# A change to a kernel

A Trainium2 kernel in raw Bass. Each change is traced through the code before it is run; then its result is given, and at the end why.

## The inputs

The reference program's inputs, by name, type and shape:

~~~text
x: float32 [8, 256, 512]
ctx_512: float32 [8, 256, 128]
L0_attn_W_qkv: float32 [512, 4096]
L0_attn_W_z: float32 [512, 2048]
L0_attn_W_b: float32 [512, 16]
L0_attn_W_a: float32 [512, 16]
L0_attn_conv_w: float32 [4096, 4]
L0_attn_dt_bias: float32 [16]
L0_attn_A_log: float32 [16]
L0_attn_norm_weight: float32 [128]
L0_attn_W_out: float32 [2048, 512]
L0_xattn_Wc: float32 [512, 512]
L0_xattn_bc: float32 [512]
L0_ffn_w_gate: float32 [2048, 512]
L0_ffn_w_up: float32 [2048, 512]
L0_ffn_w_down: float32 [512, 2048]
~~~

## The kernel

This version passes the check below. Parts that the changes do not touch are left out, as marked.

~~~python
from contextlib import ExitStack
import concourse.bass as bass
from concourse import mybir
F32 = mybir.dt.float32
F32R = mybir.dt.float32r
F16 = mybir.dt.float16
BF16 = mybir.dt.bfloat16
F8 = mybir.dt.float8e4
I32 = mybir.dt.int32
ALU = mybir.AluOpType
ACT = mybir.ActivationFunctionType
AX_X = mybir.AxisListType.X
P = 128
B, T, D = 8, 256, 512
KT = D // P
TT = B * T // P
HK, HV, DK = 8, 16, 128
PAIRS = B // 2
STEPS = HK * PAIRS
W_COLS = 6 * P
TAPS = 4
LEVELS = 6
H = P // 2
HALVES = (slice(0, H), slice(H, P))
LN_EPS = 1e-5
EPS = 1e-6
MAX_DECAY = 1e4
def bcast(ap, dim, n):
    u = ap.unsqueeze(dim)
    shape = list(u.shape)
    shape[dim] = n
    return u.to_broadcast(shape)
# ... lines 33 to 39 left out
def prepare(nc, ctx, ident, neg_half, x, W_b, W_a, conv_w, dt_bias, A_log, norm_weight):
    sh = Shared()
    def keep(name, shape, dt):
        return ctx.enter_context(nc.sbuf_tensor(name, shape, dt))
    sh.ident, sh.neg_half = ident, neg_half
    sh.ident16 = keep("ident16", [P, P], F16)
    sh.ones = keep("ones", [P, P], F32)
    sh.mask_ge = keep("mask_ge", [P, P], F32)
    sh.mask_gt = keep("mask_gt", [P, P], F32)
    sh.mask_lt = keep("mask_lt", [P, P], F32)
    sh.ones_r = keep("ones_r", [P, P], F32R)
    sh.mask_lt_r = keep("mask_lt_r", [P, P], F32R)
    sh.join_mask = keep("join_mask", [P, LEVELS, H], F16)
    sh.xn_hi = keep("xn_hi", [P, KT, B * T], F32R)
    sh.xn_lo = keep("xn_lo", [P, KT, B * T], F32R)
    sh.conv_half = keep("conv_half", [P, 4 * HK, TAPS], F32)
    sh.norm_half = keep("norm_half", [P, 1], F32)
    sh.gates = keep("gates", [P, 2 * (STEPS + 1), 16], F32)
    with ExitStack() as st:
        def sb(name, shape, dt):
            return st.enter_context(nc.sbuf_tensor(name, shape, dt))
        def ps(name, shape, dt):
            return st.enter_context(nc.psum_tensor(name, shape, dt))
        def sem(name):
            return st.enter_context(nc.semaphore(name))
# ... lines 65 to 337 left out
def delta_rule(nc, sh, W_qkv, W_z, out_t):
    with ExitStack() as st:
        def sb(name, shape, dt):
# ... lines 341 to 376 stand in the diff
        kk_off = [sb(f"kk_off{s}", [P, P], F32) for s in S]
        qk_off = [sb(f"qk_off{s}", [P, P], F32) for s in S]
        a_t = [sb(f"a_t{s}", [P, 4, P], F32) for s in S]
        ia_t = [sb(f"ia_t{s}", [P, 4, P], F32) for s in S]
# ... lines 381 to 386 stand in the diff
        i_less_r = [sb(f"i_less_r{s}", [P, 4, H], F16) for s in S]
        squared = [sb(f"squared{s}", [P, 4, P], F32) for s in S]
        inv_r = [sb(f"inv_r{s}", [P, 4, P], F32R) for s in S]
        v_r = [sb(f"v_r{s}", [P, 2, P], F32R) for s in S]
# ... lines 391 to 393 left out
        o = [sb(f"o{s}", [P, 4, P], F32) for s in S]
        w_decayed, o_off = kk_diag, qk_diag
# ... lines 396 to 402 stand in the diff
        bank_b = [st.enter_context(nc.psum_tensor(f"bank_b{s}", [P, 4, P], F32)) for s in S]
        bank_c = [st.enter_context(nc.psum_tensor(f"bank_c{s}", [P, 4, P], F32)) for s in S]
        w_in = [sem(f"w_in{i}") for i in range(RAW)]
        w_hi_done, w_lo_done = sem("w_hi_done"), sem("w_lo_done")
        proj_ps = sem("proj_ps")
# ... lines 408 to 417 stand in the diff
            return bank[:, 0:2, :].rearrange("p a (h c) -> p (a h) c", h=2)
        kk_ps, qk_ps, d_ps, mask_done = two("kk_ps"), two("qk_ps"), two("d_ps"), two("mask_done")
        kk_done, qk_done, kk_off_done, qk_off_done = two("kk_done"), two("qk_done"), two("kk_off_done"), two("qk_off_done")
        decay_done, a_done, half_done, ia_done = two("decay_done"), two("a_done"), two("half_done"), two("ia_done")
        low_done, quarter_go = two("low_done"), sem("quarter_go")
        v_ps, v_done, x0_done, t0_ps = two("v_ps"), two("v_done"), two("x0_done"), two("t0_ps")
        r_ps, r_done, x_ps, x_done, t_ps, t_done = (two("r_ps"), two("r_done"), two("x_ps"), two("x_done"), two("t_ps"),
                                                    two("t_done"))
        w_ps, w0_done, aw_ps, res_done, w_done = two("w_ps"), two("w0_done"), two("aw_ps"), two("res_done"), two("w_done")
# ... lines 427 to 434 stand in the diff
                for j in range(RAW):
                    sp.dma_start(w_raw[j][:, :, :], W_qkv.rearrange("(k p) c -> p k c", p=P)[
                        :, :, HK * DK * j:HK * DK * j + P]).then_inc(w_in[j], 16)
                for s in S:
# ... lines 439 to 445 stand in the diff
                    act.sem_inc(o0_done[s], FIRST)
                act.sem_inc(z_th_done, FIRST)
            @zero.gpsimd
# ... lines 449 to 468 stand in the diff
            def _(sp):
                def load_tile(g, ahead, to, j):
                    src, width, at = ((W_qkv, P, 0), (W_qkv, P, HK * DK), (W_qkv, 2 * P, 2 * HK * DK),
# ... lines 472 to 498 left out
            def _(pe):
                def project(n, g, p, first, last):
                    tok = bass.ds(N2 * p, N2)
                    for part in range(first, last):
# ... lines 503 to 512 left out
                        out = proj[j % 2][:, :]
                        pe.matmul(out, w_lo[:, k, cols], sh.xn_hi[:, k, tok], start=(k == 0), stop=False)
                        pe.matmul(out, w_hi[:, k, cols], sh.xn_lo[:, k, tok], start=False, stop=False)
# ... lines 516 to 544 stand in the diff
                        pe.wait_ge(kk_off_done[s], n + 1)
                        pe.wait_ge(silu_done, 3 * n + 1)
                        for hb in range(4):
                            k, e = hb // 2, hb % 2
                            at = T * s + P * k
# ... lines 550 to 560 left out
                def level_r(n, l):
                    for s in S:
                        pe.wait_ge(t_done[s], LEVELS * n + l + 1)
                        if l == LEVELS - 1:
                            pe.wait_ge(low_done[s], n + 1)
                        pe.sem_inc(quarter_go, 1)
                        for hb in range(4):
                            if l == LEVELS - 1:
                                last = pe.matmul(folded(bank_c[s])[H:, hb, :], a_low[s][0:H, hb, :], inv[s][0:H, hb, :],
                                                 start=True, stop=True)
                            else:
                                for rows in HALVES:
                                    last = pe.matmul(folded(bank_c[s])[rows, hb, :], a_half[s][rows, hb, :],
                                                     inv[s][rows, hb, :], start=True, stop=True)
                        last.then_inc(r_ps[s], 1)
                def level_x(n, l):
# ... lines 577 to 637 left out
                def sums_of_squares(n):
                    pe.wait_ge(sq_done, n + 1)
                    pe.wait_ge(proj_ev, TILES * n + 5)
                    for c in range(8):
# ... lines 642 to 652 stand in the diff
                        if projects:
                            pe.wait_ge(proj_ev, TILES * n + s + 1)
                        for e in range(2):
                            for k in range(2):
                                last = pe.transpose(proj[s][:, (2 * e + k) * P:(2 * e + k + 1) * P], o[s][:, 2 * k + e, :],
                                                    sh.ident[:, :])
                        last.then_inc(ot_ps[s], 1)
                def step(n, g, p):
                    projects = p is not None
                    def parts(first, last):
                        if projects:
                            project(n, g, p, first, last)
# ... lines 665 to 679 stand in the diff
                    for s in S:
                        solve(n, 0, s)
                    parts(19, 20)
# ... lines 683 to 690 left out
                        outputs(n, 0, s)
                        between(n, s)
# ... lines 693 to 710 stand in the diff
                step(STEPS, None, None)
                to_channels(STEPS + 1, False)
            @block.scalar
            def _(act):
                def tile_copy(n, j):
                    act.wait_ge(proj_ps, TILES * n + j + 1)
                    src = proj[j % 2][:, :]
                    if j < 4:
                        by_batch = src.rearrange("p (b t) -> p b t", b=2)
                        act.wait_ge(conv, CONVS * n + FIRST)
                        act.activation(conv_in[:, j, :, TAPS - 1:], by_batch, ACT.Copy)
                        act.wait_ge(*((qk_ps[1], n + 1) if j < 2 else (v_ps[1], n + 1)))
                        act.activation(qkv[:, j, :].rearrange("p (b t) -> p b t", b=2), by_batch, ACT.Copy,
                                       scale=taps[:, j, TAPS - 1:]).then_inc(proj_ev, 1)
                    else:
                        act.wait_ge(z_done, n + 1 + FIRST)
                        act.activation(z_raw[:, j - 4, :], src, ACT.Copy).then_inc(proj_ev, 1)
# ... lines 728 to 733 stand in the diff
                        act.wait_ge(o1_done[s], n + FIRST)
                        for hb in range(4):
# ... lines 736 to 749 stand in the diff
                        act.activation(kk_off[s][:, :], bank_a[s][:, 1, :], ACT.Copy).then_inc(kk_off_done[s], 1)
                    for s in S:
                        act.wait_ge(t0_ps[s], n + 1)
                        act.activation(inv[s][:, :, :].rearrange("p h c -> p (h c)"),
                                       bank_c[s][:, 0, :].bitcast(F16), ACT.Copy).then_inc(t_done[s], 1)
                    if project:
                        tile_copy(n, 0)
# ... lines 757 to 771 stand in the diff
                                act.wait_ge(t_ps[s], (LEVELS - 1) * n + l + 1)
                                act.activation(inv[s][:, :, :], folded(bank_b[s]), ACT.Copy).then_inc(t_done[s], 1)
                        for s in S:
# ... lines 775 to 777 left out
                            elif l == LEVELS - 2:
                                for rows in HALVES:
                                    act.activation(inv_r[s][rows, :, rows], folded(bank_a[s])[rows, :, :], ACT.Copy)
                                act.activation(inv_t[s][H:, :, :], folded(bank_a[s])[H:, :, :], ACT.Copy).then_inc(x_done[s], 1)
# ... lines 782 to 796 stand in the diff
                            act.activation(w[s][:, 2 * k:2 * k + 2, :], bank_c[s][:, 0:2, :],
                                           ACT.Copy).then_inc(w0_done[s], 1)
                    w_copy(0)
                    if project:
# ... lines 801 to 806 stand in the diff
                        act.wait_ge(v2_done[s], n + 1)
                        act.activation(v_r[s][:, :, :], v[s][:, 2:4, :], ACT.Copy).then_inc(vr_done[s], 1)
# ... lines 809 to 815 stand in the diff
                        tile_copy(n, 5)
                        act.wait_ge(proj_ev, TILES * n + TILES)
                        act.activation(z_th[:, :, :], z_raw[:, :, :], ACT.Tanh, scale=0.5).then_inc(z_th_done, 1)
# ... lines 819 to 834 stand in the diff
                def tap(n, j, k):
                    at = 2 * k + j if j < 2 else CONVS // 4 * j + k
                    out = qkv[:, j, :].rearrange("p (b t) -> p b t", b=2)
                    if k == 0:
                        dve.wait_ge(proj_ev, TILES * n + j + 1)
                    else:
                        dve.wait_ge(conv, CONVS * n + (at - 1 if j < 2 else at) + FIRST)
                    dve.scalar_tensor_tensor(out=out, in0=conv_in[:, j, :, k:k + T], scalar=taps[:, j, k:k + 1], in1=out,
                                             op0=ALU.mult, op1=ALU.add).then_inc(conv, 1)
                def silu(n, i):
                    tiles, places = (slice(2, 4), slice(0, 2)) if i == 0 else (slice(i - 1, i), slice(i - 1, i))
                    dve.wait_ge(th_done, 2 * n + (1 if i == 0 else 2))
                    dve.scalar_tensor_tensor(out=qkv[:, tiles, :], in0=th[:, places, :], scalar=1.0, in1=qkv[:, tiles, :],
                                             op0=ALU.add, op1=ALU.mult).then_inc(silu_done, 1)
                def split(j, count):
                    dve.wait_ge(w_hi_done, count)
# ... lines 851 to 871 stand in the diff
                        dve.wait_ge(z_done, n + FIRST)
                        dve.wait_ge(out_dma[s], 16 * (n + FIRST))
                        dve.scalar_tensor_tensor(out=o_out[s][:, :, :], in0=proj[s][:, :].rearrange("p (e t) -> p e t", e=2),
                                                 scalar=sh.norm_half[:, 0:1], in1=z_silu[:, :, T * s:T * s + T],
                                                 op0=ALU.mult, op1=ALU.mult).then_inc(out_done[s], 1)
                def z_gate(n):
                    dve.wait_ge(z_th_done, n + FIRST)
                    for s in S:
# ... lines 880 to 897 stand in the diff
                                          ALU.mult).then_inc(kk_done[s], 1)
# ... lines 899 to 920 left out
                    def attention(s):
                        dve.wait_ge(qk_done[s], n + 1)
                        for hb in range(4):
# ... lines 924 to 931 stand in the diff
                            if l == LEVELS - 1:
                                dve.tensor_scalar(i_less_r[s][H:, :, :], folded(bank_c[s])[H:, :, :], -1.0, None,
                                                  ALU.mult).then_inc(r_done[s], 1)
# ... lines 935 to 957 stand in the diff
                            dve.tensor_tensor(resid[s][:, 0:2, :], v[s][:, 2 * k:2 * k + 2, :], bank_b[s][:, 0:2, :],
                                              ALU.subtract).then_inc(res_done[s], 1)
# ... lines 960 to 970 left out
                    if next_g is not None:
                        split(2, TILES * next_g + 3)
                    for s in S:
# ... lines 974 to 1052 stand in the diff
                        pool.wait_ge(a_done[s], n + 1)
# ... lines 1054 to 1074 stand in the diff
                step(STEPS, False)
                normalise(STEPS + 1)
        clear_semaphores(nc, w_in[0], out_dma[1])
def attend(nc, ident, neg_half, x, ctx_in, out_t, W_out, Wc, bc, w_gate, w_up, w_down, x2_dram, xq_dram, wq_dram):
# ... lines 1079 to 1088 left out
    RAW = 3
    CHUNKS = 6
    with ExitStack() as st:
        def sb(name, shape, dt):
            return st.enter_context(nc.sbuf_tensor(name, shape, dt))
        def sem(name):
            return st.enter_context(nc.semaphore(name))
        def two(name):
            return [sem(f"{name}{u}") for u in U]
# ... lines 1098 to 1155 left out
        k_zero, ctx_k_in, ctx_v_in, rep_done, k_ps, k_done = (sem("k_zero"), sem("ctx_k_in"), sem("ctx_v_in"),
# ... lines 1157 to 1178 left out
        with nc.Block() as block:
            @block.sync
            def _(sp):
# ... lines 1182 to 1199 left out
                def load_chunk(b, i):
                    if not isinstance(b, int) or b > 0 or i >= RAW:
                        sp.wait_ge(wq_scaled, CHUNKS * b + i - RAW + 1)
                    place = wq_raw[i % RAW]
# ... lines 1204 to 1299 left out
            def _(pe):
                PIECES = 4 * KE // 2
                def project(b, first, last):
# ... lines 1303 to 1375 left out
                AHEAD = KE // 2
                def step(b, before, after, further):
                    done = AHEAD
# ... lines 1379 to 1432 left out
            def _(act):
                def split(b, u, e):
                    act.wait_ge(o_in[e], 16 * (2 * b + u + 1))
                    act.wait_ge(*((y_ps[1 - u], b + u) if e else (o_used, 2 * b + u)))
                    act.activation(o_hi[e][:, :, :], o_raw[e][:, :, :], ACT.Copy).then_inc(o_hi_done[e], 1)
# ... lines 1438 to 1542 left out
            def _(dve):
                def split(b, u, e):
                    dve.wait_ge(o_hi_done[e], 2 * b + u + 1)
                    dve.tensor_tensor(o_lo[e][:, :, :], o_raw[e][:, :, :], o_hi[e][:, :, :].bitcast(F32),
                                      ALU.subtract).then_inc(o_lo_done[e], 1)
# ... lines 1548 to 1739 left out
            def _(pool):
                pool.memset(k_blocks[:, :, :, :], 0.0).then_inc(k_zero, 1)
                def scale(b, u):
# ... lines 1743 to 1785 left out
                def step(b, before, after):
                    chunk(b, 0)
                    chunk(b, 1)
                    for u in U:
                        bias(b, u)
                    chunk(b, 2)
                    if after:
                        scale(b + 1, 0)
                    if before:
                        for u in U:
                            token_rstd(b - 1, u)
                    chunk(b, 3)
                    if before:
                        for u in U:
                            scale_tokens(b - 1, u)
                    if after:
                        scale(b + 1, 1)
                    chunk(b, 4)
                    if before:
                        for u in U:
                            quantise_tokens(b - 1, u)
                    chunk(b, 5)
# ... lines 1808 to 1822 left out
def feed_forward(nc, ident_f32, x2_dram, xq_dram, wq_dram, out):
# ... lines 1824 to 1827 left out
    HALF = KI // 2
# ... lines 1829 to 1832 left out
    with ExitStack() as st:
        def sb(name, shape, dt):
            return st.enter_context(nc.sbuf_tensor(name, shape, dt))
        def sem(name):
            return st.enter_context(nc.semaphore(name))
        def two(name):
            return [sem(f"{name}{u}") for u in U]
        ident = sb("ident_b", [P, P], BF16)
# ... lines 1841 to 1865 left out
        g_ps, silu_done, in_done = sem("g_ps"), sem("gsilu_done"), sem("in_done")
        i_blocks, i8_done, iq_done = sem("i_blocks"), [two(f"i8_done{u}") for u in U], sem("iq_done")
        iq_ps, iqt_done = two("iq_ps"), two("iqt_done")
        d_ps, y_done = sem("dn_ps"), sem("y_done")
# ... lines 1870 to 2111 left out
        ident = always.enter_context(nc.sbuf_tensor("ident", [P, P], F32))
        neg_half = always.enter_context(nc.sbuf_tensor("neg_half", [P, 8], F32))
# ... lines 2114 to 2134 left out
    for i, (shape, dtype) in enumerate(_OUTS):
# ... lines 2136 to 2140 left out
~~~

## The check

Each version is built for the chip and then run in the instruction-level simulator with its race detector on. The run must end, and the outputs must be finite and agree with the reference within bounds. A version can fail by a data race, a semaphore race, a deadlock, NaN or inf, wrong values, a read of memory that it has not written, or a refusal by the build. The simulator fills memory that was never written with NaN and refuses most reads of bytes that still belong to an earlier tile.

## Change 1, to the kernel above

~~~diff
--- before.py
+++ after.py
@@ -341,36 +341,31 @@
             return st.enter_context(nc.sbuf_tensor(name, shape, dt))
         def sem(name):
             return st.enter_context(nc.semaphore(name))
-        def over(address, name, shape, dt):
-            return nc.alloc_sbuf_tensor_at(name, shape, dt, offset=address)
-        def place():
-            return -(-nc.sbuf_base // 32) * 32
         N2 = 2 * T
         S = range(2)
         TILES = W_COLS // P
         RAW = 3
         CONVS = 4 * (TAPS - 1)
         FIRST = 1
+        LATE = 4
         w_raw = [sb(f"w_raw{i}", [P, KT, P], F32) for i in range(RAW)]
         w_hi = sb("w_hi", [P, KT, W_COLS], F32R)
         w_lo = sb("w_lo", [P, KT, W_COLS], F32R)
         taps = sb("taps", [P, 4, TAPS], F32)
         conv_in = sb("conv_in", [P, 4, 2, T + TAPS - 1], F32)
         qkv = sb("qkv", [P, 4, N2], F32)
-        th_at = place()
         th = sb("th", [P, 2, N2], F32)
-        diag = over(th_at, "diag", [P, 2, 4, P], F32R)
         z_raw = sb("z_raw", [P, 2, N2], F32)
         z_th = sb("z_th", [P, 2, N2], F32)
         z_silu = sb("z_silu", [P, 2, N2], F32)
-        k_unit = sb("k_unit", [P, N2], F32)
         sumsq = sb("sumsq", [P, 8], F32)
-        r_norm = sb("r_norm", [P, 8], F32)
-        r_hi = sb("r_hi", [P, 4], F32R)
-        r_lo = sb("r_lo", [P, 4], F32)
-        gate = sb("gate", [P, 2, 8], F32)
-        q_scale = sb("q_scale", [P, 2, 4], F32)
-        q_last = sb("q_last", [P, 2, 4], F32)
+        k_inv = sb("k_inv", [P, 4], F32)
+        k_len = sb("k_len", [P, 4], F32)
+        pos_half = sb("pos_half", [P, 4], F32)
+        gate = sb("gate", [P, 2, 4], F32)
+        gate_off = sb("gate_off", [P, 2, 4], F32)
+        q_eps = sb("q_eps", [P, 4], F32)
+        q_eps_last = sb("q_eps_last", [P, 4], F32)
         decay = [sb(f"decay{s}", [P, 4, P], F32) for s in S]
         kk_diag = [sb(f"kk_diag{s}", [P, 2, P], F32) for s in S]
         qk_diag = [sb(f"qk_diag{s}", [P, 2, P], F32) for s in S]
@@ -381,6 +376,7 @@
         attn_t = [sb(f"attn_t{s}", [P, 4, P], F32) for s in S]
         a_half = [sb(f"a_half{s}", [P, 4, H], F16) for s in S]
         a_low = [sb(f"a_low{s}", [P, 4, H], F16) for s in S]
+        g_cols = sb("g_cols", [P, 2, 8], F32)
         g_mask = [sb(f"g_mask{s}", [P, 2, 4, P], F32R) for s in S]
         inv_t = [sb(f"inv_t{s}", [P, 4, H], F16) for s in S]
         inv = [sb(f"inv{s}", [P, 4, H], F16) for s in S]
@@ -396,7 +392,6 @@
         o_out = [sb(f"o_out{s}", [P, 2, T], F32) for s in S]
         o_ss = [sb(f"o_ss{s}", [P, 4], F32) for s in S]
         o_var = [sb(f"o_var{s}", [P, 4], F32) for s in S]
-        o_pow = [sb(f"o_pow{s}", [P, 4], F32) for s in S]
         o_scale = [sb(f"o_scale{s}", [P, 4], F32) for s in S]
         proj = [st.enter_context(nc.psum_tensor(f"proj{i}", [P, N2], F32)) for i in range(2)]
         bank_a = [st.enter_context(nc.psum_tensor(f"bank_a{s}", [P, 4, P], F32)) for s in S]
@@ -408,10 +403,10 @@
         proj_ev = sem("proj_ev")
         conv = sem("conv")
         th_done, silu_done = sem("th_done"), sem("silu_done")
-        sq_done, ss_ps, ss_done, rn_done = sem("sq_done"), sem("ss_ps"), sem("ss_done"), sem("rn_done")
-        r_split, diag_done, rk_ps, k_done = sem("r_split"), sem("diag_done"), sem("rk_ps"), sem("k_done")
+        sq_done, ss_ps, ss_done, len_done = sem("sq_done"), sem("ss_ps"), sem("ss_done"), sem("len_done")
+        inv_done, eps_done = sem("inv_done"), sem("eps_done")
         z_th_done, z_done = sem("z_th_done"), sem("z_done")
-        gate_done = sem("gate_done")
+        gate_done, cols_done = sem("gate_done"), sem("cols_done")
         def two(name):
             return [sem(f"{name}{s}") for s in S]
         def folded(bank):
@@ -427,8 +422,7 @@
         wd_done, yz_ps, v2_done, vr_done, off_done = (two("wd_done"), two("yz_ps"), two("v2_done"), two("vr_done"),
                                                       two("off_done"))
         o_ps, o0_done, o1_done, oss_done, ovar = two("o_ps"), two("o0_done"), two("o1_done"), two("oss_done"), two("ovar")
-        opow, oscale, on_done, ot_ps, out_done, out_dma = (two("opow"), two("oscale"), two("on_done"), two("ot_ps"),
-                                                           two("out_done"), two("out_dma"))
+        opow, on_done, ot_ps, out_done, out_dma = two("opow"), two("on_done"), two("ot_ps"), two("out_done"), two("out_dma")
         with nc.Block() as zero:
             @zero.sync
             def _(sp):
@@ -439,7 +433,7 @@
                     sp.sem_inc(out_dma[s], 16 * FIRST)
             @zero.tensor
             def _(pe):
-                pe.sem_inc(rk_ps, FIRST)
+                pe.sem_inc(ss_ps, FIRST)
             @zero.scalar
             def _(act):
                 for s in S:
@@ -449,20 +443,24 @@
             def _(pool):
                 pool.memset(qkv[:, :, :], 0.0)
                 pool.memset(z_silu[:, :, :], 0.0)
-                pool.memset(k_unit[:, :], 0.0)
-                pool.memset(r_norm[:, :], 0.0)
+                pool.memset(k_len[:, :], 1.0)
+                pool.memset(pos_half[:, :], 0.5)
                 for s in S:
                     pool.memset(o[s][:, :, :], 0.0)
                     pool.memset(inv_r[s][:, :, :].bitcast(F32), 0.0)
-                for done in (z_done, *ia_done):
+                for done in (z_done, len_done, *ia_done):
                     pool.sem_inc(done, FIRST)
             @zero.vector
             def _(dve):
                 dve.memset(conv_in[:, :, :, :], 0.0)
                 for z in (z_raw, z_th):
                     dve.memset(z[:, :, :], 0.0)
-                dve.memset(q_scale[:, :, :], 0.0)
-                for done in (conv, k_done, *o1_done, *res_done):
+                dve.memset(gate[:, :, :], 0.0)
+                dve.memset(gate_off[:, :, :], 0.0)
+                dve.memset(q_eps[:, :], 1.0)
+                dve.memset(q_eps_last[:, :], 1.0)
+                dve.memset(g_cols[:, :, :], 0.0)
+                for done in (conv, *o1_done, *res_done):
                     dve.sem_inc(done, FIRST)
         with nc.Block() as block:
             @block.sync
@@ -516,29 +514,29 @@
                         product = pe.matmul(out, w_hi[:, k, cols], sh.xn_hi[:, k, tok], start=False, stop=(k == KT - 1))
                         if k == KT - 1:
                             product.then_inc(proj_ps, 1)
-                def decay_sums(n):
-                    pe.wait_ge(k_done, n + FIRST)
-                    for s in S:
-                        if s == 1:
+                def decay_sums(n, squares_read):
+                    if squares_read is not None:
+                        pe.wait_ge(ss_done, squares_read)
+                    for s in S:
+                        if s == 1 and squares_read is not None:
                             pe.wait_ge(proj_ev, TILES * n)
-                        pe.wait_ge(mask_done[s], 2 * n + 2)
+                        pe.wait_ge(mask_done[s], n + 1)
                         pe.matmul(proj[s][:, :], sh.mask_lt_r[:, :], g_mask[s][:, 1, :, :], start=True, stop=False)
                         pe.matmul(proj[s][:, :], sh.mask_lt_r[:, :], g_mask[s][:, 0, :, :], start=False,
                                   stop=True).then_inc(d_ps[s], 1)
                 def scores(n):
-                    pe.wait_ge(k_done, n + FIRST)
+                    k = qkv[:, 1, :]
                     blocks = [(slice(T * s, T * s + P), slice(T * s + P, T * s + T), slice(T * s, T * s + T)) for s in S]
                     for s in S:
                         b0, b1, both = blocks[s]
                         pe.wait_ge(o0_done[s], n + FIRST)
-                        pe.matmul(bank_a[s][:, 0:2, :], k_unit[:, b0], k_unit[:, both], start=True, stop=True)
-                        pe.matmul(bank_a[s][:, 2, :], k_unit[:, b1], k_unit[:, b1], start=True,
-                                  stop=True).then_inc(kk_ps[s], 1)
+                        pe.matmul(bank_a[s][:, 0:2, :], k[:, b0], k[:, both], start=True, stop=True)
+                        pe.matmul(bank_a[s][:, 2, :], k[:, b1], k[:, b1], start=True, stop=True).then_inc(kk_ps[s], 1)
                     for s in S:
                         b0, b1, both = blocks[s]
                         pe.wait_ge(res_done[s], 2 * n + FIRST)
-                        pe.matmul(bank_b[s][:, 0:2, :], k_unit[:, b0], qkv[:, 0, both], start=True, stop=True)
-                        pe.matmul(bank_b[s][:, 2, :], k_unit[:, b1], qkv[:, 0, b1], start=True,
+                        pe.matmul(bank_b[s][:, 0:2, :], k[:, b0], qkv[:, 0, both], start=True, stop=True)
+                        pe.matmul(bank_b[s][:, 2, :], k[:, b1], qkv[:, 0, b1], start=True,
                                   stop=True).then_inc(qk_ps[s], 1)
                 def values(n):
                     for s in S:
@@ -642,11 +640,6 @@
                         last = pe.matmul(proj[0][:, c:c + 1], th[:, c // 4, P * (c % 4):P * (c % 4) + P], sh.ones[:, 0:1],
                                          start=True, stop=True)
                     last.then_inc(ss_ps, 1)
-                def spread_norms(n):
-                    for i in range(2):
-                        pe.wait_ge(diag_done, 2 * n + i + 1)
-                        last = pe.matmul(proj[0][:, :], sh.ones_r[:, :], diag[:, i, :, :], start=(i == 0), stop=(i == 1))
-                    last.then_inc(rk_ps, 1)
                 def to_channels(n, projects):
                     for s in S:
                         pe.wait_ge(on_done[s], n + 1)
@@ -665,15 +658,19 @@
                     scores(n)
                     parts(0, 2)
                     first_inverse(n, 0)
-                    parts(2, 5)
+                    parts(2, 4)
                     first_inverse(n, 1)
-                    parts(5, 8)
+                    parts(4, 6)
                     values(n)
-                    for l in range(LEVELS):
-                        at, after_r, after_x = ((8, 0, 0), (8, 1, 1), (10, 1, 1), (12, 1, 1), (14, 1, 1), (16, 2, 1))[l]
+                    level_r(n, 0)
+                    parts(6, 7)
+                    level_x(n, 0)
+                    parts(7, 8)
+                    level_r(n, 1)
+                    to_channels(n, projects)
+                    level_x(n, 1)
+                    for l, (at, after_r, after_x) in enumerate(((8, 1, 1), (10, 1, 2), (13, 1, 2), (16, 2, 1)), 2):
                         level_r(n, l)
-                        if l == 0:
-                            to_channels(n, projects)
                         parts(at, at + after_r)
                         level_x(n, l)
                         parts(at + after_r, at + after_r + after_x)
@@ -693,18 +690,16 @@
                     parts(21, 23)
                     for s in S:
                         solve(n, 1, s)
-                    if projects:
-                        spread_norms(n)
                     for s in S:
                         residual(n, 1, s)
                     parts(23, 24)
                     for s in S:
                         correct(n, 1, s)
                     if projects:
-                        decay_sums(n + 1)
+                        decay_sums(n + 1, n + 1)
                     for s in S:
                         outputs(n, 1, s)
-                decay_sums(0)
+                decay_sums(0, None)
                 with pe.Fori(0, HK) as g:
                     with pe.Fori(0, PAIRS) as p:
                         step(PAIRS * g + p, g, p)
@@ -728,6 +723,16 @@
                 def split(g, j):
                     act.wait_ge(w_in[j % RAW], 16 * (TILES // RAW * g + j // RAW + 1))
                     act.activation(w_hi[:, :, P * j:P * j + P], w_raw[j % RAW][:, :, :], ACT.Copy).then_inc(w_hi_done, 1)
+                def mask_gates(n, copied):
+                    for s in S:
+                        if copied is not None:
+                            act.wait_ge(cols_done, copied)
+                            act.wait_ge(d_ps[s], copied)
+                        for i in range(2):
+                            for hb in range(4):
+                                last = act.activation(g_mask[s][:, i, hb, :], sh.mask_ge[:, :], ACT.Copy,
+                                                      scale=g_cols[:, s, 4 * i + hb:4 * i + hb + 1])
+                        last.then_inc(mask_done[s], 1)
                 def squares(n):
                     for s in S:
                         act.wait_ge(o0_done[s], n + FIRST)
@@ -736,14 +741,14 @@
                             last = act.activation(squared[s][:, hb, :], o[s][:, hb, :], ACT.Square,
                                                   accum_out=o_ss[s][:, hb:hb + 1])
                         last.then_inc(oss_done[s], 1)
-                def step(n, project, next_g):
+                def step(n, project, this_g, next_g):
                     for s in S:
                         act.wait_ge(d_ps[s], n + 1)
                         act.activation(decay[s][:, :, :], proj[s][:, :].rearrange("p (h t) -> p h t", h=4),
                                        ACT.Exp).then_inc(decay_done[s], 1)
                     squares(n)
                     act.wait_ge(conv, CONVS * n + FIRST)
-                    act.wait_ge(rk_ps, n + FIRST)
+                    act.wait_ge(ss_ps, n + FIRST)
                     act.activation(th[:, :, :], qkv[:, 2:4, :], ACT.Tanh).then_inc(th_done, 1)
                     for s in S:
                         act.wait_ge(kk_done[s], n + 1)
@@ -757,15 +762,14 @@
                     for s in S:
                         act.wait_ge(qk_done[s], n + 1)
                         act.activation(qk_off[s][:, :], bank_b[s][:, 1, :], ACT.Copy).then_inc(qk_off_done[s], 1)
+                    act.wait_ge(len_done, n + FIRST)
                     for s in S:
                         act.wait_ge(v_ps[s], n + 1)
-                        act.activation(v_r[s][:, :, :], bank_a[s][:, 0:2, :], ACT.Copy)
-                        act.activation(v[s][:, :, :], bank_a[s][:, :, :], ACT.Copy).then_inc(v_done[s], 1)
-                    for s in S:
-                        act.wait_ge(a_done[s], n + 1)
-                        act.activation(a_low[s][0:H, :, :], a_t[s][0:H, :, H:], ACT.Copy).then_inc(low_done[s], 1)
-                    if project:
-                        tile_copy(n, 1)
+                        act.activation(v_r[s][:, :, :], bank_a[s][:, 0:2, :], ACT.Copy, scale=k_len[:, 2 * s:2 * s + 1])
+                        for k in range(2):
+                            last = act.activation(v[s][:, 2 * k:2 * k + 2, :], bank_a[s][:, 2 * k:2 * k + 2, :], ACT.Copy,
+                                                  scale=k_len[:, 2 * s + k:2 * s + k + 1])
+                        last.then_inc(v_done[s], 1)
                     for l in range(LEVELS):
                         for s in S:
                             if l < LEVELS - 1:
@@ -782,15 +786,23 @@
                             else:
                                 act.activation(inv_r[s][0:H, :, H:], folded(bank_a[s])[0:H, :, :],
                                                ACT.Copy).then_inc(x_done[s], 1)
+                        if l == 0:
+                            for s in S:
+                                act.wait_ge(a_done[s], n + 1)
+                                act.activation(a_low[s][0:H, :, :], a_t[s][0:H, :, H:], ACT.Copy).then_inc(low_done[s], 1)
                         if project:
-                            if l in (2, 4):
+                            if l in (1, 3):
                                 tile_copy(n, 1 + l // 2)
                             if l == 3:
                                 act.wait_ge(conv, CONVS * n + CONVS // 2 + FIRST)
                                 act.wait_ge(silu_done, 3 * n + 1)
                                 act.activation(th[:, :, :], qkv[:, 0:2, :], ACT.Tanh).then_inc(th_done, 1)
-                            if next_g is not None and l in (0, 1, 5):
-                                split(next_g, l if l < 2 else 2)
+                            if l == 5:
+                                tile_copy(n, 3)
+                            if this_g is not None and l in (0, 1):
+                                split(this_g, 4 + l)
+                            if next_g is not None and l in (1, 2, 5):
+                                split(next_g, l - 1 if l < 5 else 2)
                     def w_copy(k):
                         for s in S:
                             act.wait_ge(w_ps[s], 4 * n + 2 * k + 1)
@@ -801,6 +813,7 @@
                         act.wait_ge(silu_done, 3 * n + 3)
                         act.activation(th[:, :, :], qkv[:, 0:2, :], ACT.Square).then_inc(sq_done, 1)
                         tile_copy(n, 4)
+                        mask_gates(n + 1, n + 1)
                         if next_g is not None:
                             split(next_g, 3)
                     for s in S:
@@ -809,7 +822,7 @@
                     for s in S:
                         for e in range(2):
                             last = act.activation(o_off[s][:, e, :], bank_b[s][:, 2 + e, :], ACT.Copy,
-                                                  scale=gate[:, s, 4 + e:5 + e])
+                                                  scale=gate_off[:, s, e:e + 1])
                         last.then_inc(off_done[s], 1)
                     w_copy(1)
                     if project:
@@ -819,16 +832,15 @@
                     for s in S:
                         act.wait_ge(o_ps[s], 2 * n + 1)
                         act.activation(o[s][:, 0:2, :], bank_a[s][:, 0:2, :], ACT.Copy).then_inc(o0_done[s], 1)
-                    if next_g is not None:
-                        for j in (4, 5):
-                            split(next_g, j)
-                for j in range(TILES):
+                for j in range(LATE):
                     split(0, j)
+                mask_gates(0, None)
                 with act.Fori(0, HK) as g:
-                    with act.Fori(0, PAIRS - 1) as p:
-                        step(PAIRS * g + p, True, None)
-                    step(PAIRS * g + PAIRS - 1, True, g + 1)
-                step(STEPS, False, None)
+                    step(PAIRS * g, True, g, None)
+                    with act.Fori(1, PAIRS - 1) as p:
+                        step(PAIRS * g + p, True, None, None)
+                    step(PAIRS * g + PAIRS - 1, True, None, g + 1)
+                step(STEPS, False, None, None)
                 squares(STEPS + 1)
             @block.vector
             def _(dve):
@@ -851,21 +863,13 @@
                     cols = slice(P * j, P * j + P)
                     dve.tensor_tensor(w_lo[:, :, cols], w_raw[j % RAW][:, :, :], w_hi[:, :, cols].bitcast(F32),
                                       ALU.subtract).then_inc(w_lo_done, 1)
-                def keep_scale(n):
-                    for s in S:
-                        dve.wait_ge(oscale[s], n)
-                    dve.wait_ge(gate_done, 4 * n)
-                    dve.tensor_copy(q_last[:, :, :], q_scale[:, :, :]).then_inc(gate_done, 1)
                 def variances(n):
                     for s in S:
                         dve.wait_ge(oss_done[s], n + 1)
-                        dve.wait_ge(gate_done, 4 * n + 1)
-                        dve.tensor_tensor(o_var[s][:, :].rearrange("p (k e) -> p k e", k=2),
-                                          o_ss[s][:, :].rearrange("p (k e) -> p k e", k=2),
-                                          bcast(q_last[:, 1, 2 * s:2 * s + 2], 2, 2), ALU.mult).then_inc(ovar[s], 1)
-                    for s in S:
-                        dve.wait_ge(ovar[s], 2 * n + 1)
-                        dve.tensor_scalar(o_var[s][:, :], o_var[s][:, :], 1.0 / DK, EPS, ALU.mult, ALU.add).then_inc(ovar[s], 1)
+                        dve.scalar_tensor_tensor(out=o_var[s][:, :].rearrange("p (k e) -> p k e", k=2),
+                                                 in0=o_ss[s][:, :].rearrange("p (k e) -> p k e", k=2), scalar=1.0 / DK,
+                                                 in1=bcast(q_eps_last[:, 2 * s:2 * s + 2], 2, 2),
+                                                 op0=ALU.mult, op1=ALU.add).then_inc(ovar[s], 1)
                 def gated(n):
                     for s in S:
                         dve.wait_ge(ot_ps[s], n + 1)
@@ -880,18 +884,29 @@
                         dve.wait_ge(out_done[s], n + 1)
                     dve.scalar_tensor_tensor(out=z_silu[:, :, :], in0=z_th[:, :, :], scalar=1.0, in1=z_raw[:, :, :],
                                              op0=ALU.add, op1=ALU.mult).then_inc(z_done, 1)
-                def next_gate(n):
-                    keep_scale(n)
-                    dve.wait_ge(rn_done, n)
+                def key_gate(n):
+                    dve.wait_ge(ss_done, n)
+                    dve.reciprocal(k_inv[:, :], sumsq[:, 4:8]).then_inc(inv_done, 1)
+                    dve.wait_ge(inv_done, n)
+                    dve.tensor_tensor(gate[:, :, :].rearrange("p s (k e) -> p s k e", k=2),
+                                      sh.gates[:, bass.ds(2 * n, 2), 0:4].rearrange("p s (k e) -> p s k e", k=2),
+                                      bcast(k_inv[:, :].rearrange("p (s k) -> p s k", k=2), 3, 2),
+                                      ALU.mult).then_inc(gate_done, 1)
+                def off_gate(n):
                     for s in S:
                         dve.wait_ge(off_done[s], n)
-                    dve.tensor_copy(gate[:, :, :], sh.gates[:, bass.ds(2 * n, 2), 0:8]).then_inc(gate_done, 1)
-                    dve.wait_ge(gate_done, 4 * n + 1)
-                    dve.tensor_scalar(q_scale[:, 0, :], r_norm[:, 0:4], float(DK) ** -0.5, None,
+                        dve.wait_ge(ovar[s], n)
+                    dve.tensor_copy(gate_off[:, :, 0:2], sh.gates[:, bass.ds(2 * n, 2), 4:6])
+                    dve.tensor_tensor(gate_off[:, :, 2:4], sh.gates[:, bass.ds(2 * n, 2), 6:8],
+                                      bcast(k_inv[:, :].rearrange("p (s k) -> p s k", k=2)[:, :, 0], 2, 2),
                                       ALU.mult).then_inc(gate_done, 1)
-                    dve.wait_ge(gate_done, 4 * n + 3)
-                    dve.tensor_tensor(q_scale[:, 1, :], q_scale[:, 0, :], q_scale[:, 0, :], ALU.mult).then_inc(gate_done, 1)
-                def step(n, project, next_g):
+                    dve.tensor_copy(q_eps_last[:, :], q_eps[:, :]).then_inc(eps_done, 1)
+                    dve.wait_ge(eps_done, 2 * n - 1)
+                    dve.tensor_scalar(q_eps[:, :], sumsq[:, 0:4], float(DK) * EPS, None, ALU.mult).then_inc(eps_done, 1)
+                def step(n, project, this_g, next_g):
+                    if project:
+                        dve.wait_ge(mask_done[1], n + 1)
+                        dve.tensor_copy(g_cols[:, :, :], sh.gates[:, bass.ds(2 * n + 2, 2), 8:16]).then_inc(cols_done, 1)
                     for s in S:
                         dve.wait_ge(kk_ps[s], n + 1)
                         dve.tensor_tensor(kk_diag[s][:, :, :], bank_a[s][:, 0:3:2, :], bcast(sh.mask_gt[:, :], 1, 2),
@@ -924,8 +939,6 @@
                             dve.scalar_tensor_tensor(out=attn_t[s][:, hb, :], in0=decay[s][:, hb, :],
                                                      scalar=gate[:, s, hb:hb + 1], in1=qk_diag[s][:, hb // 2, :],
                                                      op0=ALU.mult, op1=ALU.mult)
-                    if project:
-                        tap(n, 0, 0)
                     for l in range(LEVELS):
                         for s in S:
                             dve.wait_ge(r_ps[s], LEVELS * n + l + 1)
@@ -935,23 +948,29 @@
                             else:
                                 dve.tensor_tensor(i_less_r[s][:, :, :], folded(bank_c[s]),
                                                   bcast(sh.join_mask[:, l + 1, :], 1, 4), ALU.mult).then_inc(r_done[s], 1)
-                        if l == 0:
+                        if l == 1:
                             gated(n)
-                        if l == 3:
-                            z_gate(n)
                         if l == 5:
                             attention(0)
                         if project:
-                            if l in (1, 2):
-                                tap(n, 1, l - 1)
-                                tap(n, 0, l)
+                            if l == 0:
+                                tap(n, 0, 0)
+                            if l == 2:
+                                tap(n, 1, 0)
+                                tap(n, 0, 1)
                             if l == 3:
+                                tap(n, 1, 1)
+                                tap(n, 0, 2)
                                 tap(n, 1, 2)
                             if l == 4:
                                 silu(n, 1)
                                 silu(n, 2)
-                            if next_g is not None and l in (1, 3):
-                                split(l // 2, TILES * next_g + l // 2 + 1)
+                        if l == 4:
+                            z_gate(n)
+                        if this_g is not None and l in (0, 1):
+                            split(4 + l, TILES * this_g + 5 + l)
+                        if next_g is not None and l in (2, 3):
+                            split(l - 2, TILES * next_g + l - 1)
                     def take_residual(k):
                         for s in S:
                             dve.wait_ge(aw_ps[s], 2 * n + k + 1)
@@ -974,79 +993,67 @@
                         add_correction(0, s)
                         dve.wait_ge(w_done[s], 2 * n + 1)
                         for e in range(2):
-                            last = dve.tensor_scalar(w_decayed[s][:, e, :], w[s][:, e, :], gate[:, s, 6 + e:7 + e], None,
+                            last = dve.tensor_scalar(w_decayed[s][:, e, :], w[s][:, e, :], gate_off[:, s, 2 + e:3 + e], None,
                                                      ALU.mult)
                         last.then_inc(wd_done[s], 1)
                     if project:
-                        dve.wait_ge(ss_ps, n + 1)
+                        dve.wait_ge(ss_ps, n + 1 + FIRST)
                         dve.tensor_scalar(sumsq[:, :], proj[0][:, 0:8], EPS, None, ALU.add).then_inc(ss_done, 1)
                     v_tap(2, 2)
                     for s in S:
                         dve.wait_ge(yz_ps[s], n + 1)
                         for e in range(2):
                             last = dve.scalar_tensor_tensor(out=v[s][:, 2 + e, :], in0=bank_b[s][:, e, :],
-                                                            scalar=gate[:, s, 4 + e:5 + e], in1=v[s][:, 2 + e, :],
+                                                            scalar=gate_off[:, s, e:e + 1], in1=v[s][:, 2 + e, :],
                                                             op0=ALU.mult, op1=ALU.add)
                         last.then_inc(v2_done[s], 1)
                     v_tap(3, 0)
                     if next_g is not None:
                         split(3, TILES * next_g + 4)
                     if project:
-                        dve.wait_ge(rk_ps, n + 1 + FIRST)
-                        dve.wait_ge(silu_done, 3 * n + 3)
-                        dve.tensor_tensor(k_unit[:, :], qkv[:, 1, :], proj[0][:, :], ALU.mult).then_inc(k_done, 1)
+                        key_gate(n + 1)
                     take_residual(1)
                     v_tap(3, 1)
                     for s in S:
                         add_correction(1, s)
                     v_tap(3, 2)
                     if project:
-                        next_gate(n + 1)
+                        off_gate(n + 1)
                     for s in S:
                         dve.wait_ge(o_ps[s], 2 * n + 2)
                         dve.wait_ge(off_done[s], n + 1)
                         dve.tensor_tensor(o[s][:, 2:4, :], bank_c[s][:, 0:2, :], o_off[s][:, :, :],
                                           ALU.subtract).then_inc(o1_done[s], 1)
-                    if next_g is not None:
-                        for j in (4, 5):
-                            split(j, TILES * next_g + j + 1)
-                for j in range(TILES):
+                for j in range(LATE):
                     split(j, j + 1)
-                next_gate(0)
                 with dve.Fori(0, HK) as g:
                     dve.wait_ge(conv, CONVS * PAIRS * g + FIRST)
                     by_kind = sh.conv_half[:, 0:2 * HK, :].rearrange("p (a h) j -> p a h j", a=2)
                     dve.tensor_copy(taps[:, 0:2, :], by_kind[:, :, bass.ds(g, 1), :].rearrange("p a h j -> p a (h j)"))
                     dve.tensor_copy(taps[:, 2:4, :], sh.conv_half[:, bass.ds(2 * HK + 2 * g, 2), :])
                     dve.drain()
-                    with dve.Fori(0, PAIRS - 1) as p:
-                        step(PAIRS * g + p, True, None)
-                    step(PAIRS * g + PAIRS - 1, True, g + 1)
-                step(STEPS, False, None)
-                keep_scale(STEPS + 1)
+                    step(PAIRS * g, True, g, None)
+                    with dve.Fori(1, PAIRS - 1) as p:
+                        step(PAIRS * g + p, True, None, None)
+                    step(PAIRS * g + PAIRS - 1, True, None, g + 1)
+                step(STEPS, False, None, None)
+                for s in S:
+                    dve.wait_ge(ovar[s], STEPS + 1)
+                dve.wait_ge(eps_done, 2 * STEPS)
+                dve.tensor_copy(q_eps_last[:, :], q_eps[:, :]).then_inc(eps_done, 1)
+                dve.wait_ge(eps_done, 2 * STEPS + 1)
                 variances(STEPS + 1)
                 gated(STEPS + 1)
             @block.gpsimd
             def _(pool):
                 def normalise(n):
                     for s in S:
-                        pool.wait_ge(ovar[s], 2 * n + 2)
-                        pool.tensor_tensor(o_pow[s][:, :], o_var[s][:, :], sh.neg_half[:, 0:4], ALU.pow).then_inc(opow[s], 1)
+                        pool.wait_ge(ovar[s], n + 1)
+                        pool.tensor_tensor(o_scale[s][:, :], o_var[s][:, :], sh.neg_half[:, 0:4], ALU.pow).then_inc(opow[s], 1)
                     for s in S:
                         pool.wait_ge(opow[s], n + 1)
-                        pool.tensor_tensor(o_scale[s][:, :].rearrange("p (k e) -> p k e", k=2),
-                                           o_pow[s][:, :].rearrange("p (k e) -> p k e", k=2),
-                                           bcast(q_last[:, 0, 2 * s:2 * s + 2], 2, 2), ALU.mult).then_inc(oscale[s], 1)
-                    for s in S:
-                        pool.wait_ge(oscale[s], n + 1)
                         pool.tensor_tensor(o[s][:, :, :], o[s][:, :, :], bcast(o_scale[s][:, :], 2, P),
                                            ALU.mult).then_inc(on_done[s], 1)
-                def mask_gates(n):
-                    for s in S:
-                        for i in range(2):
-                            g_cols = sh.gates[:, bass.ds(2 * n + s, 1), 8 + 4 * i:12 + 4 * i].rearrange("p a h -> p (a h)")
-                            pool.tensor_tensor(g_mask[s][:, i, :, :], bcast(sh.mask_ge[:, :], 1, 4), bcast(g_cols, 2, P),
-                                               ALU.mult).then_inc(mask_done[s], 1)
                 def step(n, project):
                     normalise(n)
                     for s in S:
@@ -1054,21 +1061,10 @@
                         pool.tensor_tensor(ia_t[s][:, :, :], a_t[s][:, :, :], bcast(sh.ident[:, :], 1, 4),
                                            ALU.add).then_inc(ia_done[s], 1)
                     if project:
+                        pool.wait_ge(ss_done, n + 1)
                         for s in S:
-                            pool.wait_ge(d_ps[s], n + 1)
-                        mask_gates(n + 1)
-                        pool.wait_ge(ss_done, n + 1)
-                        pool.tensor_tensor(r_norm[:, :], sumsq[:, :], sh.neg_half[:, :], ALU.pow).then_inc(rn_done, 1)
-                        pool.wait_ge(rn_done, n + 1)
-                        pool.tensor_tensor(r_hi[:, :], r_norm[:, 4:8], sh.ones[:, 0:4], ALU.mult).then_inc(r_split, 1)
-                        pool.tensor_tensor(diag[:, 0, :, :], bcast(sh.ident[:, :], 1, 4), bcast(r_norm[:, 4:8], 2, P),
-                                           ALU.mult).then_inc(diag_done, 1)
-                        pool.wait_ge(r_split, 2 * n + 1)
-                        pool.tensor_tensor(r_lo[:, :], r_norm[:, 4:8], r_hi[:, :].bitcast(F32), ALU.subtract).then_inc(r_split, 1)
-                        pool.wait_ge(r_split, 2 * n + 2)
-                        pool.tensor_tensor(diag[:, 1, :, :], bcast(sh.ident[:, :], 1, 4), bcast(r_lo[:, :], 2, P),
-                                           ALU.mult).then_inc(diag_done, 1)
-                mask_gates(0)
+                            pool.wait_ge(v_done[s], n + 1)
+                        pool.tensor_tensor(k_len[:, :], sumsq[:, 4:8], pos_half[:, :], ALU.pow).then_inc(len_done, 1)
                 with pool.Fori(0, HK) as g:
                     with pool.Fori(0, PAIRS) as p:
                         step(PAIRS * g + p, True)
~~~

### Trace

1. Hunks in order.
 - Allocation: `over`/`place`, `diag`, `k_unit`, `r_norm`, `r_hi`, `r_lo`, `q_scale`, `q_last`, `o_pow` go. `k_inv`, `k_len`, `pos_half`, `gate` [P,2,4], `gate_off` [P,2,4], `q_eps`, `q_eps_last`, `g_cols` and `LATE = 4` come.
 - Semaphores: `rn_done, r_split, diag_done, rk_ps, k_done, oscale` go. `len_done, inv_done, eps_done, cols_done` come.
 - Zero block: `ss_ps`, `len_done` get FIRST; `k_done` loses it; new memsets.
 - PE: `decay_sums(n, squares_read)`, `scores` on raw `qkv[:, 1, :]`, `spread_norms` removed, part schedule changed.
 - ACT: `mask_gates` moved here from Pool; value copies scaled by `k_len`; tile copies and splits reordered.
 - DVE: `key_gate`, `off_gate`, `g_cols` copy, `variances` fused, taps reordered.
 - Pool: `normalise` shortened, `k_len` pow.

2. Algebra. Let k = unnormalised key, L = |k|, s2 = L². The old matrix is beta·decay·(k̂·k̂); the new one takes raw kk with `gate = gates[0:4] * 1/s2`. Scaled values: with unknown u' = L·u, rows of v scale by a constant L per channel only if L is per token. `sumsq` is [P, 8], columns c = 4 q then 4 k blocks, with one row per token, because `matmul(proj[0][:, c:c+1], th block, ones)` sums over channels for each token. So L differs by token. k̂_i·k̂_j = k_i·k_j/(L_i L_j). With u = u'·(1/L): L_i u_i + sum beta_i decay (k_i·k_j)/(L_j) u_j = beta L_i v; writing y_j = u_j/L_j gives y_i·L_i² + beta sum decay (k_i·k_j) y_j = beta L_i v_i, thus y_i + (beta_i/s2_i) sum decay kk y_j = (beta_i/s2_i) L_i v_i. This matches a gate of beta/s2 and values times L. State k^T y equals k̂^T u. `gate_off[2:4]` for w decay is also times 1/s2, while columns 0:2 are plain copies of `sh.gates` columns 4:6. Consistent.

3. q side. Output is unscaled by the q norm; old variance was ss·(q_scale²)/DK + EPS with q_scale = DK^-0.5/|q|, followed by q_scale·pow. RMS normalisation gives o/ sqrt(ss/DK + EPS·DK·|q|²). New: `q_eps = sumsq * DK*EPS`, `o_var = ss/DK + q_eps_last`. Equal. Does `gate_off[:, :, 2:4]` using only `[:, :, 0]` of k fit? `w_decayed` takes e in 0..1 and corresponds to block 0 keys. It fits.

4. `k_len` index: pow with `pos_half` gives sumsq[4:8]^0.5, layout column 2s+k, as used by `scale=k_len[:, 2*s+k:...]`. `v_r` reads `bank_a[:, 0:2]`, block k=0, scale 2s. Right. Can a step-0 pow of initial data matter? `k_len` starts at 1.0, and qkv zero in the first step. Finite. `sumsq` later has EPS added, so reciprocal is finite up to about 1e6.

5. Is `sumsq` overwritten while others read it? Writer: DVE in step n after `ss_ps >= n+1+FIRST`. Readers: Pool pow in step n-1 (waits `ss_done >= n`, `v_done >= n`), and DVE itself, whose reads are covered by the later `o1_done`, which ACT waits for before it raises `oss_done`, on which DVE waits in `variances`. The write in step n has to follow Pool's `len_done` n+FIRST. ACT waits `len_done >= n+FIRST` before `v_done` of step n; DVE reaches the write after the solve and `w_done`, which follow `v_done`. Pool's pow done before. Closed by `act.wait_ge(len_done, n + FIRST)`.
 `k_len` write in step n waits `v_done[s] >= n+1`: earlier ACT readers are done. Closed.

6. DVE `key_gate(n+1)`: `dve.wait_ge(ss_done, n)` covers the RAW. `k_inv` WAR against `off_gate` of the previous step: same engine, the reader `off_gate` increments `gate_done`, which nothing printed in the diff waits on except possibly unseen lines; the later `o1_done`, which ACT waits for before it raises `oss_done`, on which DVE waits in `variances`, covers it. `gate` write WAR: readers are DVE only (`attention`, the kk gate). Left-out lines 899 to 920 hold the `gate` reader for a_t. The old waits used `gate_done` at 4n+2-type values; the new counter gets two increments per step. Would an unseen wait on `gate_done` survive? The hunk header for the old text counts lines 899–920 unchanged, with `gate[:, s, hb]` there. Old increments: `keep_scale` 1, `next_gate` 3, so an index-n wait such as `4*n+...` for reading gate would need to appear there if it existed. The visible `attention` has only `qk_done`. The unseen lines cannot be decided.

7. Where did the old ordering of gate between steps come from? At step 0 `gate` was written by `next_gate(0)`; now memset to 0. Then beta=0 in step 0, qkv = 0. The old step 0 had k_unit = 0, so equal results.

8. `off_gate(n+1)` argument N=n+1: waits `off_done[s] >= N`, ACT's `o_off` scale reads of step n: done. `ovar[s] >= N`: increments by DVE itself in `variances`, one per step now; variances(n) in step n gives n+1. Same-engine write after read of `q_eps_last`. `eps_done >= 2N-1`: increments per step two, in step n the first makes 2n+1 = 2N-1. Exact. `gate_off` WAR with DVE readers `v2` (last `v2_done`) is covered by the wait on `off_done`, which ACT raises after its wait on `v2_done`. RAW of `q_eps` by `tensor_copy` against the previous step's write at eps_done 2n: is there a wait? In step n the copy reads `q_eps`, written in step n-1, whose completion count is 2n; only `2N-1 = 2n+1` is waited, after the copy. The tail code does wait `eps_done, 2 * STEPS`. In the loop the read is a whole step later; DVE's own output was incremented long before, but no wait on that semaphore stands between. Other DVE waits between do carry it only if a later DVE instruction's increment implies earlier ones complete, which strict FIFO supports: the `scalar_tensor_tensor` to `o[s]` is later and incremented `o1_done`, waited by ACT, on whose results DVE waits. Closed for in-order completion.
 In step n, `variances(n)` reads `q_eps_last` written in step n-1 likewise. Closed through `oss_done`, which follows `o1_done` by ACT's wait.

9. `mask_gates` on ACT: `cols_done >= n+1` after DVE copied `gates[2n+2..]` at the top of step n; DVE waits `mask_done[1] >= n+1`. Initially `mask_gates(0, None)` gives mask_done 1 using zero `g_cols`; step n's `mask_gates(n+1)` makes n+2. PE `decay_sums(n)` waits n+1. Zero gates at step 0: decay exp(0)=1. For step 0 the old code loaded gates[0..1]; the array has `2 * (STEPS + 1)` rows. Are rows 0,1 zero-valued? All inputs are zero there, so decay is immaterial. `mask_done[0]` is ordered before `mask_done[1]` on ACT. `d_ps[s] >= n+1` protects `g_mask`. Output F32R by ACT with scale operand [P,1]; `mask_ge` is F32: legal.

10. Deadlock around `mask_gates(n+1)` at ACT: needs cols_done (DVE step top, early) and d_ps n+1 (earlier). No cycle.

11. PE `decay_sums(n+1, n+1)`: waits `ss_done >= n+1`, since proj[0] held squares read by DVE; then s=1 waits `proj_ev >= TILES*(n+1)`, tile 5 in proj[1]. proj[0] also held tile 4, read before `sums_of_squares` by `proj_ev ... + 5`. Good. `decay_sums(0, None)` without waits: proj untouched. Next step's projection into proj[0] must wait for ACT's `decay` read; in left-out project lines, with `to_channels` now at l=1 mid projection.

12. `to_channels` moved. Old: after parts(5,8) and level_r(0) with 8 parts done; a tile is KT = 4 parts, so 24 parts are 6 tiles, 8 parts are tiles 0 and 1. New: parts 0-2, 2-4, 4-6, 6-7, 7-8, then level_r(1), to_channels. It waits `proj_ev >= TILES*n+s+1`: tile 0 and 1 evicted. ACT: tile_copy(0) after t0; tile_copy(1) now sits at `l in (1, 3)`: `1 + l//2`: l=1 gives 1, l=3 gives 2, and l=5 gives tile 3. So tile 1 is evicted by ACT after its l=1 copies, that is, after `x_done` level 1.
 Does ACT's level-1 work depend on PE past to_channels? ACT at l=1 waits for what PE `level_x(n,1)` produces: the printed wait is `t_ps[s] >= (LEVELS-1)*n + l + 1`, and x copies waited on x_ps, from `level_x`.

13. Question: does PE reach `level_x(n,1)` before `to_channels` finishes? In code:
 ```
 level_r(n, 1)
 to_channels(n, projects)
 level_x(n, 1)
 ```
 PE blocks in `to_channels` at s=1 on `proj_ev >= TILES*n + 2`, which is ACT's `tile_copy(n, 1)`. In ACT's loop body for l=1, the t/x block comes first: left-out lines 775 to 777 hold the head of the second `for s`, and the printed lines show `if l < LEVELS - 1` with `act.wait_ge(t_ps[s], ...l+1)` and the copy of `folded(bank_b[s])` into `inv` and the `x_done` copies of `folded(bank_a[s])`. `tile_copy(n, 1)` follows inside `if project: if l in (1, 3)`.14. Test of the producer of `t_ps`. `level_r` is printed whole and increments only `r_ps`; `first_inverse` feeds `t0_ps`. The count (LEVELS-1)·n + l + 1 is five per step, so one comes from each of levels 0 to 4, and `level_r(n, l+1)` needs `t_done` from it. The only level-wise PE call left is `level_x(n, l)` (body left out). The data says the same: the new `inv` at level l needs `i_less_r` from DVE's `r_done` of level l. So `t_ps` = 2 in step 0 comes from `level_x(0, 1)`.

15. By hand, n = 0, s = 0,1:
 - ACT: tile_copy(0,0) gives `proj_ev` = 1. Level 0 passes: `t_ps` = 1 from `level_x(0,0)`. Then splits. Level 1: waits `t_ps[0] >= 2`.
 - PE: parts to 8, `level_r(0,1)` issued, then `to_channels(0, True)`: s=0 needs `on_done[0] >= 1` and `proj_ev >= 1`, met. s=1 needs `proj_ev >= 2`. The only second increment is `tile_copy(0, 1)`, after ACT's level-1 block.
 - PE is in order, so `level_x(0,1)` is behind this wait. ACT is in order, so tile 1 is behind `t_ps >= 2`. Each waits for the other.
 The earlier ordering had tile 1 copied before the `for l` loop and `to_channels` ahead of `level_x(n, 0)`, so this cycle was absent. DVE then stalls in `gated(0)` on `ot_ps[1]`.

16. Could another increment raise `proj_ev` to 2? Its printed increments are only those of `tile_copy`, and no FIRST is given to it in the changed zero-block lines. The next `split` calls raise `w_hi_done` only. The cycle stands.

17. Remaining places. `split(this_g, 4 + l)` with `LATE = 4`: step PAIRS·g handles tiles 4, 5 in l = 0 and 1, before parts 16. Fine by count. `act.Fori(1, PAIRS - 1)` runs p = 1, 2, covering four pairs. Space shrinks or grows by under a KiB apart from `k_unit`'s removal; no sum is needed.

18. Weighing. The algebra, the gate buffers and the new counters hold as far as printed. The wait cycle at level 1 of step 0 is independent of timing: PE in `to_channels` on `proj_ev >= 2`, ACT on `t_ps >= 2`. It rests on `level_x` being the producer of `t_ps`, which the counts require. The forecast is a hang in the first step.

Verdict before the run: it deadlocks (chance of passing: 6 in 100).

### Result

The version deadlocked.

~~~text
DeadlockException: Deadlock detected!
simulate(): machine quiescent with 15 timeline(s) still parked — deadlock:
  Core 0: PE waits for ACT, ACT waits for PE.
  The program has branches, so an instruction said to be still to come may never run.
  Core 0: PE is stuck at I-1178 (Matmult, kernel.py:650): proj_ev (Sem125) is 1 and must be >= 2. ACT I-2100 (Activation, kernel.py:718) adds 1 on each pass of its loop, and ACT is stuck in that loop at I-2141; 17 more instructions would add to it.
  Core 0: ACT is stuck at I-2141 (Activation, kernel.py:777): t_ps0 (Sem182) is 1 and must be >= 2. PE I-1116 (Matmult, kernel.py:591) adds 1 on each pass of its loop, and PE is stuck in that loop at I-1178; 9 more instructions would add to it.
  Core 0: SP is stuck at I-10916 (FusedRegOps, just before kernel.py:474): w_lo_done (
~~~

## Trying a fix

Steps 13 to 15 found it: PE waits in `to_channels` for `proj_ev` 2 (it is 1), ACT for `t_ps0` 2 (it is 1). Calling `to_channels` after `level_x(n, 1)` frees ACT to reach `tile_copy(n, 1)`. The SP line is cut.

~~~diff
--- before.py
+++ after.py
@@ -668,6 +668,6 @@
                     parts(7, 8)
                     level_r(n, 1)
+                    level_x(n, 1)
                     to_channels(n, projects)
-                    level_x(n, 1)
                     for l, (at, after_r, after_x) in enumerate(((8, 1, 1), (10, 1, 2), (13, 1, 2), (16, 2, 1)), 2):
                         level_r(n, l)
~~~

PE now issues `level_x(n, 1)` before it waits for tile 1. DVE raises `r_done` for level 1 before `gated(n)`, so that wait closes no new cycle. The transposes still precede part 8, the first of tile 2. No count or allocation changes. The remaining risk is a later stall or a race in the new schedule, for instance around left-out waits on `gate_done`, the projection banks or the late weight splits; success is more likely than not. Chance of passing: 76 in 100.

The patched version passed the check.

The run confirms the cure: with `level_x(n, 1)` ahead of `to_channels(n, projects)` every step ends, with no race reported and values in bounds; the patched version was not run on a chip. It gives up only the transposes' place between `level_r(n, 1)` and `level_x(n, 1)`; the rest of the change stays. Calling `tile_copy(n, 1)` at l = 0 on ACT is another place to mend.

## Why change 1 failed

The rule, from the code and the message, is that each engine's stream stops at an unmet wait, so an increment later in that stream cannot meet it. Before the change, tile 1 was copied ahead of ACT's level loop, so the wait in `to_channels` needed nothing issued behind it. A chip would hang as well: the Trainium skill's page on debugging hangs lists unsatisfiable semaphore waits as a cause (not run).

The trace in hindsight. Steps 13 to 16 decided it. Step 14 inferred the `t_ps` producer from the counts, since the body of `level_x` is left out. The message names PE as the producer, and the patched version passes once `level_x(n, 1)` is issued first, which bears the inference out.

False side steps:
- Step 2, "unknown u' = L·u": its own algebra uses y = u/L.
- Step 6, "4n+2-type values": the old waits were `4 * n`, `4 * n + 1` and `4 * n + 3`.
- Step 8, "the `scalar_tensor_tensor` to `o[s]`": that write is `dve.tensor_tensor` with `ALU.subtract`.
- Step 11, "`decay_sums(0, None)` without waits": `pe.wait_ge(mask_done[s], n + 1)` still runs for both s.
- Step 14, `level_r` "increments only `r_ps`": it also runs `pe.sem_inc(quarter_go, 1)`. The conclusion about `t_ps` is not affected.

Step 6's doubt about unseen `gate_done` waits was not settled by the message. The patched version leaves `gate_done` as it is and passed, so no such wait fails there.

To carry over. When a change moves a wait in one engine's stream, or the increment that it needs in another's, list what each stream must pass before reaching them, and check that the increment's engine does not first need, directly or through other engines, something issued behind the wait.
